# A change to a kernel

A Trainium2 kernel in raw Bass. Each change is traced through the code before it is run; then its result is given, and at the end why.

## The inputs

From the reference program:

~~~python
kernel_name = 'mk_xattn_ffn_d1_seqx_r4_f50d2b'
~~~

The reference program's inputs, by name, type and shape:

~~~text
x: float32 [8, 256, 512]
ctx_2048: float32 [8, 256, 512]
mask_Bx1x2048_fk1: float32 [8, 1, 512]
L0_xattn_Wq: float32 [256, 256]
L0_xattn_bq: float32 [256]
L0_xattn_Wk: float32 [256, 256]
L0_xattn_bk: float32 [256]
L0_xattn_Wv: float32 [256, 256]
L0_xattn_bv: float32 [256]
L0_ffn_gate_w: float32 [8, 512]
L0_ffn_w1: float32 [8, 704, 512]
L0_ffn_w2: float32 [8, 512, 352]
~~~

## The kernel

This version passes the check below. Parts that the changes do not touch are left out, as marked.

~~~python
from contextlib import ExitStack
import numpy as np
import concourse.bass as bass
from concourse import mybir
F32 = mybir.dt.float32
BF16 = mybir.dt.bfloat16
U32 = mybir.dt.uint32
I32 = mybir.dt.int32
ALU = mybir.AluOpType
ACT = mybir.ActivationFunctionType
X = mybir.AxisListType.X
B, C, T = 8, 256, 512
H, D = 16, 16
P = 128
UNITS = B * C // P
UH = P // D
NEG = 1.0e6
SCALE = 1.0 / float(np.sqrt(D))
EPS = 1e-5
E, I = 8, 352
TOKENS = B * C
CAP = TOKENS + P
ROW = T + 2
NT = 48
PAIRS = [(0, 0), (0, 1), (0, 2), (1, 0), (1, 1), (2, 0)]
# ... lines 26 to 31 stand in the diff
WN = W1N + W2N
OFFSET, EXPERT, ROWS = range(3)
WRING = 3
ICHUNKS = [(0, 128), (128, 128), (256, 96)]
FIRST, LAST = -5, UNITS + 2
CHUNKS = 6
NPAIR = 16
LEAD = 4
NSLOT = 2
NSC = 3
def has(n):
    return 0 <= n < UNITS
def half(n):
    return n % 2
# ... lines 46 to 49 left out
def rows(n):
    return slice(n * P, n * P + P)
# ... lines 52 to 60 stand in the diff
    def total(self):
        return self.step * len(self.no)
def pairs_of(n, s):
    first = LEAD + 2 * s
    if first < NPAIR:
        return [first, first + 1] if has(n + 1) else []
# ... lines 67 to 97 stand in the diff
def build(nc, x, ctxt, mask, maskc, maskd, wq, wk, wv, bq, bk, bv, gate, w1, w2, ident, ut, iotas, out):
    top = ExitStack()
    with top:
# ... lines 101 to 106 stand in the diff
        routed_d = dram("routed_d", [E * CAP + 4 * P, ROW], F32)
        keep = {}
# ... lines 109 to 111 left out
        idf = ksb("idf", [P, P], F32)
        counts = ksb("counts", [P, E], F32)
        io = ksb("io", [P, 96], F32)
        wring = ksb("wring", [P, WRING * WN], F32)
        tab = ksb("tab", [1, 3, NT], I32)
        ends = ksb("ends", [1, E], I32)
        pairi = ksb("pairi", [1, 4], I32)
        pad = ksb("pad", [P, ROW], F32)
        weights_in = [top.enter_context(nc.semaphore(f"weights_in{e}")) for e in range(E)]
        def load_expert(eng, e, chunk):
# ... lines 122 to 126 left out
            elif chunk == 4:
                eng.dma_start(wring[:, at + W1N:at + W1N + 2 * T].rearrange("p (c o) -> p c o", c=2),
                              w2[e, 0:2 * P, :].rearrange("(c p) o -> p c o", p=P)
                              ).then_inc(weights_in[e], 16)
            else:
# ... lines 132 to 141 stand in the diff
            return st.enter_context(nc.sbuf_tensor(name, shape, dt))
        def sem(name):
            return st.enter_context(nc.semaphore(name))
# ... lines 145 to 152 left out
        mall = sb("mall", [B, T])
        mrow = sb("mrow", [B, 2, T], BF16)
# ... lines 155 to 161 left out
        qkf = sb("qkf", [P, 2, 2, T])
        rest = sb("rest", [P, 2, T])
        parts = sb("parts", [P, 2, 3, T], BF16)
        qk = [sb(f"qk{i}", [P, 2, UH, T], BF16) for i in range(2)]
        qs, ks = ([t[:, side] for t in qk] for side in range(2))
        vp = [sb(f"vp{i}", [P, 4, UH, 32]) for i in range(2)]
        pr = [sb(f"pr{i}", [P, 4, T]) for i in range(2)]
        ov = sb("ov", [P, 2, T])
        mx = sb("mx", [P, 2, 32])
        mxr = sb("mxr", [32, P])
        mxt = sb("mxt", [32, 3, P], BF16)
# ... lines 173 to 181 left out
        xt = sb("xt", [P, 4, P])
# ... lines 183 to 192 left out
        before = sb("before", [P, E], BF16)
        first = sb("first", [1, E], BF16)
        junk = sb("junk", [P, 2, E])
        f = sb("f", [P, 6, E])
# ... lines 197 to 202 stand in the diff
        pos = sb("pos", [P, 2, 2], U32)
        tiles = [st.enter_context(nc.psum_tensor(f"tile{i}", [P, 2, T], F32)) for i in range(NSLOT)]
        sc = [st.enter_context(nc.psum_tensor(f"sc{i}", [P, T], F32)) for i in range(NSC)]
        pvb = st.enter_context(nc.psum_tensor("pvb", [P, T], F32))
        io_in = sem("io_in")
        mask_in = sem("mask_in")
        wq_in = sem("wq_in")
        wk_in = sem("wk_in")
# ... lines 211 to 224 stand in the diff
        pved = Count(sem("pved"), of(0, *range(8)))
        pv_out = Count(sem("pv_out"), of(0, 0, 1))
        pv_kept = [Count(sem(f"pv_kept{g}"), of(0, "g"), 16) for g in range(2)]
        x_in = [Count(sem(f"x_in{h}"), lambda n, h=h: ["x"] if has(n + 5) and half(n + 5) == h else [], 16)
                for h in range(2)]
        ctx_in = Count(sem("ctx_in"), lambda n: ["c"] if half(n) and has(n + 3) else [], 32)
        stats = Count(sem("stats"), of(5, "s", "a"))
# ... lines 232 to 243 stand in the diff
        den_in = Count(sem("den_in"), of(-1, "d"), 16)
        rec_made = Count(sem("rec_made"), of(-1, "r", "m"))
        rec_kept = Count(sem("rec_kept"), of(-1, "k"), 16)
        post_in = Count(sem("post_in"), of(-1, "p"), 32)
        rb_in = Count(sem("rb_in"), of(-1, "rb"), 16)
        post = Count(sem("post"), of(-1, "mul", "x1"))
        x1_kept = Count(sem("x1_kept"), of(-2, "x"), 16)
        stats2 = Count(sem("stats2"), of(-2, "s", "a"))
# ... lines 252 to 267 left out
        const = ((idf[:, :], ident),
                 (wv_s[:, :, :], wv.rearrange("(c p) o -> p c o", p=P)),
                 (bv_s[:, :], bv.rearrange("(o c) -> o c", o=1).broadcast_to([P, C])),
                 (mc[:, :, :], maskc),
                 (utf[:, :], ut),
                 (gate_s[:, :, :], gate.rearrange("(c p) e -> p c e", p=P)),
# ... lines 274 to 286 stand in the diff
                w = u + 3
                rows_ = slice(batch(w) * C, batch(w) * C + C)
                if (due := ready.at(u - 1, "v")) is not None:
                    sp.wait_ge(ready.sem, due)
                if (due := drained.at(u - 3, "k")) is not None:
                    sp.wait_ge(drained.sem, due)
                sp.dma_start(cin[:, parity(w)], ctxt[rows_, :].rearrange("(c p) t -> p c t", p=P)
                             ).then_inc(ctx_in.sem, 16)
                sp.dma_start(mb[:, parity(w), :], mask[batch(w):batch(w) + 1, :].broadcast_to([P, T])
                             ).then_inc(ctx_in.sem, 16)
            def load_x(u):
                w = u + 5
                if (due := normed.at(u - 2, "n")) is not None:
                    sp.wait_ge(normed.sem, due)
                sp.dma_start(xin[:, half(w), :], x[rows(w), :]).then_inc(x_in[half(w)].sem, 16)
            def stack(w, g):
                if (due := scored.at(w - 2, (4 * g + 3, 3))) is not None:
                    sp.wait_ge(scored.sem, due)
                heads = slice(4 * g, 4 * g + 4)
                sp.dma_start(qk[half(w)][0:BIAS_ROW, :, heads, :],
                             stack_d[half(w), :, :, :, heads, :].rearrange("s i d h t -> (i d) s h t")
                             ).then_inc(stacked[g].sem, 16)
                sp.dma_start(qk[half(w)][BIAS_ROW:BIAS_ROW + 1, :, heads, :],
                             mrow_d[batch(w):batch(w) + 1]).then_inc(stacked[g].sem, 16)
            def keep_split(u, side):
                w = u + 3 - side
                if (due := stacked[1].at(w - 3, "g")) is not None:
                    sp.wait_ge(stacked[1].sem, due)
                sp.wait_ge(split[side].sem, split[side].at(u, 3))
                for first, n, part in RUNS:
                    if side == 0:
                        src = parts[:, 0, part:part + 1, :].broadcast_to([P, n, T])
                    else:
                        src = parts[:, 1, 0:n, :]
                    sp.dma_start(stack_d[half(w), side, first:first + n].rearrange("i d h t -> (d h) i t"), src
                                 ).then_inc(split_kept[side].sem, 16)
# ... lines 323 to 347 left out
            def store_recip(u):
                sp.wait_ge(rec_made.sem, rec_made.at(u, "m"))
                sp.dma_start(recip_d[half(u - 1)].rearrange("h (j t) -> (h j) t", t=32), rec[:, 1, :]
                              ).then_inc(rec_kept.sem, 16)
            def load_recip(u):
                sp.wait_ge(rec_kept.sem, rec_kept.at(u, "k"))
                if (due := post.at(u - 1, "mul")) is not None:
# ... lines 355 to 362 stand in the diff
                if has(u + 5):
                    load_x(u)
                for n in (2 * u - 2, 2 * u - 1):
                    if 0 <= n < WRING * CHUNKS:
# ... lines 367 to 372 stand in the diff
                    load_product(u)
# ... lines 374 to 377 left out
                if has(u + 2):
                    sp.wait_ge(split_kept[0].sem, split_kept[0].at(u - 1, "k"))
                    sp.wait_ge(split_kept[1].sem, split_kept[1].at(u, "k"))
                    stack(u + 2, 0)
# ... lines 382 to 384 left out
                    load_recip(u)
# ... lines 386 to 399 stand in the diff
                                 ).then_inc(padded, 16)
                sp.dma_start(out[TOKENS:TOKENS + P, :], pad[:, 0:T]).then_inc(padded, 16)
            load_x(-5)
# ... lines 403 to 420 stand in the diff
                    pads()
# ... lines 422 to 425 left out
            for e in range(E):
                row = sp.value_load(padrow[0:1, e:e + 1], min_val=e * CAP, max_val=e * CAP + TOKENS)
                sp.dma_start(routed_d[bass.ds(row, P), :], pad[:, :]).then_inc(padded, 16)
            sp.wait_ge(padded, 16 * (E + 5))
        @block.gpsimd
        def _(pool):
# ... lines 432 to 436 left out
            def values_out(u):
                w = u + 1
                pool.wait_ge(const_loaded, CONST)
                pool.wait_ge(drained.sem, drained.at(u, "v"))
                if (due := pved.at(u - 1, 7)) is not None:
                    pool.wait_ge(pved.sem, due)
                pool.tensor_tensor(vp[half(w)][:, :, :, 0:D],
                                   vt[:, :, :].rearrange("p c (h d) -> p c h d", d=D),
                                   mc[:, batch(w), :].rearrange("p (c a b) -> p c a b", a=1, b=1)
                                   .broadcast_to([P, 4, UH, D]), ALU.mult).then_inc(vmade.sem, 1)
# ... lines 447 to 449 left out
                pool.wait_ge(ready.sem, ready.at(u - 1, "ranks"))
# ... lines 451 to 471 left out
            def batch_rstd(u):
                at = ln[:, half(u + 5), :]
                pool.wait_ge(stats.sem, stats.at(u, "a"))
                pool.tensor_scalar(at[:, 9:10], at[:, 7:8], EPS, None, ALU.add).then_inc(rstd.sem, 1)
                pool.wait_ge(rstd.sem, rstd.at(u, "eps"))
                pool.tensor_tensor(at[:, 8:9], at[:, 9:10], io[:, 1:2], ALU.pow).then_inc(rstd.sem, 1)
            def token_rstd(u):
# ... lines 479 to 481 left out
                pool.tensor_tensor(l2[:, 8:9], l2[:, 9:10], io[:, 1:2], ALU.pow).then_inc(rstd2.sem, 1)
            def part(u, side):
                w = u + 3 - side
                src = qkf[:, half(w), side, :]
# ... lines 486 to 493 stand in the diff
                pool.wait_ge(done.sem, done.at(u, 0))
                pool.tensor_tensor(rest[:, side, :], src, parts[:, side, 0, :], ALU.subtract
                                   ).then_inc(done.sem, 1)
                pool.wait_ge(done.sem, done.at(u, 1))
                pool.tensor_scalar(parts[:, side, 1, :], rest[:, side, :], 1.0, None, ALU.mult
                                   ).then_inc(done.sem, 1)
                pool.wait_ge(done.sem, done.at(u, 2))
# ... lines 501 to 515 left out
            batch_rstd(-5)
            batch_rstd(-4)
            pool.wait_ge(normed.sem, normed.at(-4, "n"))
            ones_of(1)
            part(-3, 0)
# ... lines 521 to 527 stand in the diff
                    token_rstd(u)
                if has(u + 1):
                    values_out(u)
# ... lines 531 to 540 left out
        def _(act):
# ... lines 542 to 547 left out
                act.wait_ge(ready.sem, ready.at(u, "xT"))
                if (due := drained.at(u - 1, "logits")) is not None:
                    act.wait_ge(drained.sem, due)
                nc.scalar.activation(xt[:, :, :], tiles[TILE_NO[u, "xT"] % NSLOT][:, 0, :]
                                     .rearrange("p (c o) -> p c o", c=4), ACT.Copy).then_inc(xt_out.sem, 1)
# ... lines 553 to 575 left out
            for dst, src, loaded in early:
# ... lines 577 to 584 stand in the diff
        @block.vector
        def _(dve):
            def batch_stats(u, step):
                w = u + 5
                if not has(w):
                    return
                at = ln[:, half(w), :]
                if step == 0:
                    dve.wait_ge(x_in[half(w)].sem, x_in[half(w)].at(u, "x"))
                    if (due := normed.at(u - 2, "n")) is not None:
                        dve.wait_ge(normed.sem, due)
                    dve.bn_stats(at[:, 0:6], xin[:, half(w), :]).then_inc(stats.sem, 1)
                if step == 1:
                    dve.wait_ge(stats.sem, stats.at(u, "s"))
                    dve.bn_aggr(at[:, 6:8], at[:, 0:6]).then_inc(stats.sem, 1)
# ... lines 600 to 642 left out
            def tile_of(u, name):
                dve.wait_ge(ready.sem, ready.at(u, name))
                return tiles[TILE_NO[u, name] % NSLOT]
            def maximum(u, j):
                w = unit_of(u, j)
                if not has(w):
                    return
# ... lines 650 to 656 stand in the diff
                    return
                t = tile_of(u, "maxT")[0:32, 0, 0:P]
                if (due := maxrows.at(u - 1, "m")) is not None:
                    dve.wait_ge(maxrows.sem, due)
                dve.tensor_copy(mxt[:, 0, :], t).then_inc(maxsplit.sem, 1)
                dve.wait_ge(maxsplit.sem, maxsplit.at(u, "p0"))
                dve.tensor_tensor(mxr[:, :], t, mxt[:, 0, :], ALU.subtract).then_inc(drained.sem, 1)
                dve.wait_ge(drained.sem, drained.at(u, "maxT"))
# ... lines 665 to 671 left out
                    dve.tensor_copy(lg[:, :], tile_of(u, "logits")[:, 0, 0:E]).then_inc(drained.sem, 1)
                if step == 1:
                    dve.wait_ge(drained.sem, drained.at(u, "logits"))
# ... lines 675 to 699 left out
                    t = tile_of(u, "ranks")
# ... lines 701 to 707 left out
                    dve.wait_ge(drained.sem, drained.at(u, "ranks"))
# ... lines 709 to 711 left out
            def projection_out(u, side):
                w = u + 3
                if not has(w):
                    return
                t = tile_of(u, "qk"[side])
                dve.wait_ge(ctx_in.sem, ctx_in.at(w - 3 - half(w), "c"))
                if (due := split[side].at(u - 2 + side, 1)) is not None:
                    dve.wait_ge(split[side].sem, due)
                dve.scalar_tensor_tensor(
                    out=qkf[:, half(w), side, :], in0=t[:, 0, :],
                    scalar=bqk[:, side, half(w):half(w) + 1], in1=mb[:, parity(w), :],
                    op0=ALU.add, op1=ALU.mult).then_inc(drained.sem, 1)
            def values_out(u):
                w = u + 1
                if not has(w):
                    return
                t = tile_of(u, "v")
                if (due := vmade.at(u - 1, "v")) is not None:
                    dve.wait_ge(vmade.sem, due)
                dve.tensor_tensor(vt[:, :, :], t[:, 0, :].rearrange("p (c o) -> p c o", c=4),
                                  bv_s[:, half(w) * P:half(w) * P + P].rearrange("p (a o) -> p a o", a=1)
                                  .broadcast_to([P, 4, P]), ALU.add).then_inc(drained.sem, 1)
# ... lines 734 to 739 stand in the diff
                token_stats(u, 1)
                values_out(u)
                maximum(u, 8)
# ... lines 743 to 748 stand in the diff
                maximum(u, 11)
                batch_stats(u, 1)
                reciprocals(u, 1)
                projection_out(u, 0)
                maximum(u, 12)
# ... lines 754 to 813 left out
            def key_parts(u):
# ... lines 815 to 824 left out
                dve.wait_ge(split[1].sem, split[1].at(u, 2))
                dve.tensor_tensor(parts[:, 1, 2, :], rest[:, 1, :], parts[:, 1, 1, :], ALU.subtract
                                  ).then_inc(split[1].sem, 1)
            dve.memset(pad[:, 0:T + 1], 0.0).then_inc(const_made, 1)
            dve.memset(ones[:, :], 1.0).then_inc(const_made, 1)
            dve.memset(before[:, :], 0.0).then_inc(const_made, 1)
            for u in (-5, -4):
                batch_stats(u, 0)
# ... lines 833 to 876 stand in the diff
            dve.tensor_copy(counts[:, :], tiles[0][:, 0, 0:E]).then_inc(counted, 1)
# ... lines 878 to 880 left out
        def _(pe):
            def slot(u, name):
                i = TILE_NO[u, name]
                if i >= NSLOT:
                    last = TILES[i - NSLOT]
                    if last[1] == "xT":
                        pe.wait_ge(xt_out.sem, xt_out.at(*last))
                    else:
                        pe.wait_ge(drained.sem, drained.at(*last))
                return tiles[i % NSLOT]
# ... lines 891 to 896 stand in the diff
                    pe.wait_ge(exped.sem, due)
                nc.tensor.matmul(sc[(32 * u + 4 * s + j) % NSC][:, :],
                                 ks[half(u)][0:ALL_ROWS, h, c * P:c * P + P],
                                 qs[half(u)][0:ALL_ROWS, h, :], start=True, stop=True
# ... lines 901 to 917 stand in the diff
                if s == 0:
                    pe.wait_ge(vmade.sem, vmade.at(u - 1, "v"))
                    if (due := pv_out.at(u - 1, 1)) is not None:
# ... lines 921 to 924 left out
                for i in range(4):
                    last = nc.tensor.matmul(pvb[32 * i:32 * i + 32, :], vp[half(u)][:, c, 4 * g + i, :],
                                            pr[s % 2][:, i, :], start=(c == 0), stop=(c == 3))
                last.then_inc(pved.sem, 1)
            def project(u, side):
                w = u + 3
                if not has(w):
                    return
                t = slot(u, "qk"[side])
                if side == 0:
                    pe.wait_ge(normed.sem, normed.at(w - 4 - half(w), "n"))
                else:
                    pe.wait_ge(ctx_in.sem, ctx_in.at(w - 3 - half(w), "c"))
                weight, source = ((wq_s, xh), (wk_s, cin))[side]
                for c in range(2):
                    last = nc.tensor.matmul(t[:, 0, :], weight[:, c, half(w) * P:half(w) * P + P],
                                            source[:, parity(w), c, :], start=(c == 0), stop=(c == 1))
                last.then_inc(ready.sem, 1)
            def values(u):
                w = u + 1
                if not has(w):
                    return
                t = slot(u, "v")
                for s in range(4):
                    for c in range(2):
                        last = nc.tensor.matmul(t[:, 0, s * P:s * P + P],
                                                cin[:, parity(w), c, s * P:s * P + P],
                                                wv_s[:, c, half(w) * P:half(w) * P + P],
                                                start=(c == 0), stop=(c == 1))
                last.then_inc(ready.sem, 1)
            def transpose_tokens(u):
# ... lines 956 to 959 left out
                for c in range(4):
                    last = nc.tensor.transpose(t[:, 0, c * P:c * P + P],
                                               xa[:, half(u), 0, c * P:c * P + P], idf[:, :])
                last.then_inc(ready.sem, 1)
            def logits(u):
                if not has(u - 2):
                    return
                pe.wait_ge(xt_out.sem, xt_out.at(u, "xT"))
                t = slot(u, "logits")
                for c in range(4):
                    last = nc.tensor.matmul(t[:, 0, 0:E], xt[:, c, :], gate_s[:, c, :],
                                            start=(c == 0), stop=(c == 3))
                last.then_inc(ready.sem, 1)
            def ranks(u):
# ... lines 974 to 989 left out
            def unit(u):
                for s in range(8):
# ... lines 992 to 1004 left out
                    if s == 7:
# ... lines 1006 to 1011 stand in the diff
                        project(u, 0)
                    if s == 4:
                        transpose_tokens(u)
                    if s == 5:
                        logits(u)
                    if s == 6:
                        transpose_maxima(u)
                    if s == 7:
                        project(u, 1)
            pe.wait_ge(wq_in, 32)
            project(-3, 0)
            pe.wait_ge(wk_in, 32)
# ... lines 1024 to 1043 stand in the diff
            pe.wait_ge(drained.sem, drained.total())
            nc.tensor.matmul(tiles[0][:, 0, 0:E], ones[:, :], before[:, :], start=True, stop=True).then_inc(counted, 1)
def experts(nc, load_expert, wring, weights_in, out, routed_d, idf, tab, ends, pairi):
    st = ExitStack()
    with st:
        def sb(name, shape, dt=F32):
            return st.enter_context(nc.sbuf_tensor(name, shape, dt))
        def sem(name):
            return st.enter_context(nc.semaphore(name))
        xl = sb("xl", [P, 2, ROW])
        xt = [sb(f"xtile{i}", [P, 4, P]) for i in range(2)]
        sg = sb("sg", [P, 2, I])
        ac = sb("ac", [P, 2, I])
        at = sb("at", [P, len(ICHUNKS), P])
# ... lines 1058 to 1064 left out
        gp = [pb(f"gp{i}") for i in range(2)]
        up = [pb(f"up{i}") for i in range(2)]
        passed = sem("passed")
        experts_in = sem("experts_in")
# ... lines 1069 to 1075 stand in the diff
        def entry(eng, row, n, top):
            return eng.value_load(tab[0:1, row, bass.ds(n, 1)], min_val=0, max_val=top)
        def pairs(eng):
            return eng.value_load(pairi[0:1, 1:2], min_val=TOKENS // P,
# ... lines 1080 to 1088 left out
        def later(n, back):
            return not isinstance(n, int) or n >= back
# ... lines 1091 to 1103 left out
        def _(dve):
            count = pairs(dve)
            def fetch(n, k):
# ... lines 1107 to 1112 stand in the diff
            def note(n, k):
                if later(n, 2):
                    dve.wait_ge(y_added, (n - 1) * 16)
                dve.wait_ge(xt_made, n + 1)
                dve.tensor_copy(metay[:, k, :], meta[:, k, 0:1]).then_inc(noted, 1)
                dve.tensor_copy(ids[:, k, :], meta[:, k, 1:2]).then_inc(noted, 1)
            def finish(n, k):
                dve.wait_ge(at_ready, n + 1)
# ... lines 1121 to 1124 left out
                dve.tensor_copy(at[0:I - 2 * P, 2, :], atp[0:I - 2 * P, 2 * P:3 * P]
                                ).then_inc(at_made, 1)
            def scale(n, k):
                dve.wait_ge(down_done, n + 2)
# ... lines 1129 to 1146 stand in the diff
            finish(last, 1)
            scale(last, 1)
        @block.scalar
        def _(act):
            count = pairs(act)
            def load(n, k):
                if later(n, 2):
                    act.wait_ge(xt_made, n - 1)
                row = entry(act, ROWS, n, E * CAP + 3 * P)
# ... lines 1156 to 1162 stand in the diff
            load(0, 0)
# ... lines 1164 to 1182 left out
        def _(pe):
            count = pairs(pe)
            def transpose_rows(n, k):
                pe.wait_ge(xl_in[k], ((n - k) // 2 + 1) * 16)
                if later(n, 1):
                    pe.wait_ge(xt_made, n)
# ... lines 1189 to 1207 stand in the diff
                    pe.wait_ge(at_made, n)
                for c, (o, w) in enumerate(ICHUNKS):
                    last = nc.tensor.transpose(atp[0:w, c * P:c * P + P], ac[:, k, o:o + w], idf[:, :])
                last.then_inc(at_ready, 1)
            def down(n, k):
                off = entry(pe, OFFSET, n, (WRING - 1) * WN)
# ... lines 1214 to 1216 left out
                for c, (o, w) in enumerate(ICHUNKS):
                    last = nc.tensor.matmul(dp[:, :], at[0:w, c, :], wring[0:w, bass.ds(off + (W1N + c * T), T)],
                                            start=(c == 0), stop=(c == len(ICHUNKS) - 1))
# ... lines 1220 to 1229 stand in the diff
            transpose_rows(0, 0)
            tiles(pe, tile, count)
            last = last_tile(pe)
            transpose_act(last, 1)
# ... lines 1234 to 1272 left out
~~~

## The check

Each version is built for the chip and then run in the instruction-level simulator with its race detector on. The run must end, and the outputs must be finite and agree with the reference within bounds. A version can fail by a data race, a semaphore race, a deadlock, NaN or inf, wrong values, a read of memory that it has not written, or a refusal by the build. The simulator fills memory that was never written with NaN and refuses most reads of bytes that still belong to an earlier tile.

## Change 1, to the kernel above

~~~diff
--- before.py
+++ after.py
@@ -26,6 +26,7 @@
 RUNS = [(0, 3, 0), (3, 2, 1), (5, 1, 2)]
 BIAS_ROW = D * len(PAIRS)
 MAX_ROW = BIAS_ROW + 1
+GROUP = 32
 RAW_ROWS = BIAS_ROW + 1
 ALL_ROWS = MAX_ROW + 3
 W1N, W2N = 4 * 2 * I, 3 * T
@@ -52,9 +53,10 @@
 class Count:
     def __init__(self, sem, events, step=1):
         self.sem, self.step, self.no = sem, step, {}
-        for n in range(FIRST, LAST + 1):
-            for name in events(n):
-                self.no[n, name] = len(self.no) + 1
+        if callable(events):
+            events = [(n, name) for n in range(FIRST, LAST + 1) for name in events(n)]
+        for event in events:
+            self.no[event] = len(self.no) + 1
     def at(self, n, name, back=0):
         no = self.no.get((n, name))
         return None if no is None or no <= back else (no - back) * self.step
@@ -67,31 +69,28 @@
     return [first - NPAIR, first - NPAIR + 1] if has(n + 2) else []
 def unit_of(n, m):
     return n + 1 if m >= LEAD else n + 2
+def fillers(n, s):
+    return ((["v"] if s == 1 and has(n + 1) else []) + (["q"] if s == 3 and has(n + 3) else [])
+            + (["xT"] if s == 4 and has(n - 2) else []) + (["logits"] if s == 5 and has(n - 2) else [])
+            + (["maxT"] if s == 6 and has(n + 1) else []) + (["k"] if s == 7 and has(n + 3) else []))
 def tile_events(n):
     ev = []
-    if n == -2:
-        return ["q", "k"] + [("max", m) for m in range(LEAD)]
-    if n == -1:
-        return ([("max", m) for m in range(LEAD, NPAIR)]
-                + ["maxT", "v", ("max", 0), ("max", 1), "q", ("max", 2), ("max", 3), "k"])
     for s in range(8):
-        max_ = [("max", m) for m in pairs_of(n, s)]
-        if s == 7:
-            ev += max_[:1] + ["ranks"] * has(n - 2) + max_[1:] + ["k"] * has(n + 3)
-            continue
-        ev += max_
-        if s == 1 and has(n + 1):
-            ev.append("v")
-        if s == 3 and has(n + 3):
-            ev.append("q")
-        if s == 4 and has(n - 2):
-            ev.append("xT")
-        if s == 5 and has(n - 2):
-            ev.append("logits")
-        if s == 6 and has(n + 1):
-            ev.append("maxT")
+        max_ = [(n, ("max", m)) for m in pairs_of(n, s)]
+        ev += max_[:1]
+        if s == 7 and has(n - 2):
+            ev.append((n, "ranks"))
+        ev += max_[1:]
+        ev += [(n, name) for name in fillers(n, s)]
+        if n == 0 and s == 0:
+            ev.append((-1, "q"))
+        if n == 0 and s == 2:
+            ev.append((-1, "k"))
     return ev
-TILES = [(n, name) for n in range(FIRST, LAST + 1) for name in tile_events(n)]
+FIRST_TILES = ([(-3, "q"), (-3, "k"), (-2, "q"), (-2, "k")] + [(-2, ("max", m)) for m in range(LEAD)]
+               + [(-1, ("max", m)) for m in range(LEAD, NPAIR)] + [(-1, "maxT"), (-1, ("max", 0)), (-1, ("max", 1)),
+               (-1, "v"), (-1, ("max", 2)), (-1, ("max", 3))])
+TILES = FIRST_TILES + [tile for n in range(LAST + 1) for tile in tile_events(n)]
 TILE_NO = {tile: i for i, tile in enumerate(TILES)}
 def step_events(n):
     return [(s, j) for s in range(8) for j in range(4)] if has(n) else []
@@ -101,6 +100,7 @@
         def dram(name, shape, dt):
             return nc.dram_tensor(name, shape, dt, kind="Internal").ap()
         stack_d = dram("stack_d", [2, 2, len(PAIRS), D, UH, T], BF16)
+        mf_d = dram("mf_d", [2, T], F32)
         mrow_d = dram("mrow_d", [B, 2, 4, T], BF16)
         pv_d = dram("pv_d", [2, 2, 4, 32, T], F32)
         recip_d = dram("recip_d", [2, UH, T], F32)
@@ -132,10 +132,10 @@
                 eng.dma_start(wring[0:I - 2 * P, at + W1N + 2 * T:at + WN], w2[e, 2 * P:I, :]
                               ).then_inc(weights_in[e], 16)
         attention(nc, load_expert, x, ctxt, mask, maskc, maskd, wq, wk, wv, bq, bk, bv, gate, ident, ut, iotas,
-                  out, stack_d, mrow_d, pv_d, recip_d, routed_d, idf, counts, io, tab, ends, pairi, pad)
+                  out, stack_d, mf_d, mrow_d, pv_d, recip_d, routed_d, idf, counts, io, tab, ends, pairi, pad)
         experts(nc, load_expert, wring, weights_in, out, routed_d, idf, tab, ends, pairi)
 def attention(nc, load_expert, x, ctxt, mask, maskc, maskd, wq, wk, wv, bq, bk, bv, gate, ident, ut, iotas,
-              out, stack_d, mrow_d, pv_d, recip_d, routed_d, idf, counts, io, tab, ends, pairi, pad):
+              out, stack_d, mf_d, mrow_d, pv_d, recip_d, routed_d, idf, counts, io, tab, ends, pairi, pad):
     st = ExitStack()
     with st:
         def sb(name, shape, dt=F32):
@@ -197,6 +197,8 @@
         fi = sb("fi", [P, 2, E], I32)
         padrow = sb("padrow", [1, E], I32)
         ge = sb("ge", [1, 3, NT * E])
+        qf = pr[0][:, :, :].rearrange("p (g s) t -> p g s t", g=2)
+        mf = ge[:, :, :].rearrange("o a b -> o (a b)")[:, 0:2 * T].rearrange("o (s t) -> o s t", s=2)
         tf = sb("tf", [1, 8, NT])
         pairf = sb("pairf", [1, 2])
         posf = sb("posf", [P, 2])
@@ -211,14 +213,16 @@
         const_loaded = sem("const_loaded")
         const_made = sem("const_made")
         mask_made = sem("mask_made")
+        mf_kept = sem("mf_kept")
+        qf_in = sem("qf_in")
         mrow_kept = sem("mrow_kept")
         ones_made = sem("ones_made")
         plan = sem("plan")
         padded = sem("padded")
         def of(ahead, *names):
             return lambda n: list(names) if has(n + ahead) else []
-        ready = Count(sem("tile_ready"), tile_events)
-        drained = Count(sem("tile_drained"), lambda n: [t for t in tile_events(n) if t != "xT"])
+        ready = Count(sem("tile_ready"), TILES)
+        drained = Count(sem("tile_drained"), [t for t in TILES if t[1] != "xT"])
         xt_out = Count(sem("xt_out"), of(-2, "xT"))
         scored = Count(sem("scored"), step_events)
         exped = Count(sem("exped"), step_events)
@@ -232,12 +236,8 @@
         rstd = Count(sem("rstd"), of(5, "eps", "pow"))
         normed = Count(sem("normed"), of(5, "n"))
         split = [Count(sem(f"split{side}"), of(3 - side, 0, 1, 2, 3)) for side in range(2)]
-        split_kept = [Count(sem(f"split_kept{side}"), lambda n, w=3 - side: ["k"] if 0 < n + w < UNITS else [], 3 * 16)
-                      for side in range(2)]
-        stacked = [Count(sem(f"stacked{g}"), lambda n, w=2 - g: ["g"] if 0 < n + w < UNITS else [], 32)
-                   for g in range(2)]
-        first_moved = [sem(f"first_moved{side}") for side in range(2)]
-        first_mask = sem("first_mask")
+        split_kept = [Count(sem(f"split_kept{side}"), of(3 - side, "k"), 3 * 16) for side in range(2)]
+        stacked = [Count(sem(f"stacked{g}"), of(2 - g, "g"), 32) for g in range(2)]
         vmade = Count(sem("vmade"), of(1, "v"))
         maxsplit = Count(sem("maxsplit"), of(1, "p0", "p1", "p2"))
         maxrows = Count(sem("maxrows"), of(1, "m"), 48)
@@ -274,13 +274,11 @@
                  (md[:, :, :], maskd))
         CONST = 16 * len(const)
         MADE = 6
-        def first_stack(eng, u, side):
-            for part in range(3):
-                eng.wait_ge(split[side].sem, split[side].at(u, (0, 2, 3)[part]))
-                for i, pair in enumerate(PAIRS):
-                    if pair[side] == part:
-                        eng.dma_start(qk[0][i * D:i * D + D, side, :, :].rearrange("d h t -> d (h t)"),
-                                      parts[:, side, part, :]).then_inc(first_moved[side], 16)
+        def heads_in(eng, heads):
+            eng.wait_ge(drained.sem, drained.at(-3, "k"))
+            for h in heads:
+                at = GROUP * (h % 4)
+                eng.dma_start(qf[at:at + D, h // 4, :, :], qkf[h::UH, 0, :, :]).then_inc(qf_in, 16)
         @block.sync
         def _(sp):
             def load_ctx(u):
@@ -355,8 +353,17 @@
                     sp.wait_ge(post.sem, due)
                 sp.dma_start(rb[:, :], recip_d[half(u - 1)].rearrange("h (o t) -> h o t", o=1)
                               .broadcast_to([UH, D, T])).then_inc(rb_in.sem, 16)
+            def keep_maxima(u):
+                w = u + 1
+                sp.wait_ge(maxsplit.sem, maxsplit.at(u, "p2"))
+                if (due := scored.at(u - 1, (7, 3))) is not None:
+                    sp.wait_ge(scored.sem, due)
+                for i in range(3):
+                    sp.dma_start(qs[half(w)][MAX_ROW + i:MAX_ROW + i + 1, :, :]
+                                 .rearrange("o h (c t) -> o (h c) t", t=P), mxt[:, i, :]
+                                 ).then_inc(maxrows.sem, 16)
             def unit(u):
-                if has(u) and has(u + 1):
+                if u and has(u + 1):
                     stack(u + 1, 1)
                 if half(u) and has(u + 3):
                     load_ctx(u)
@@ -367,6 +374,8 @@
                         load_expert(sp, n // CHUNKS, n % CHUNKS)
                 if has(u - 1):
                     store_product(u - 1, 1)
+                if u == 0:
+                    keep_split(-1, 0)
                 if has(u + 2):
                     keep_split(u, 1)
                 if has(u - 1):
@@ -386,14 +395,7 @@
                 if has(u + 3):
                     keep_split(u, 0)
                 if has(u + 1):
-                    w = u + 1
-                    sp.wait_ge(maxsplit.sem, maxsplit.at(u, "p2"))
-                    if (due := scored.at(u - 1, (7, 3))) is not None:
-                        sp.wait_ge(scored.sem, due)
-                    for i in range(3):
-                        sp.dma_start(qs[half(w)][MAX_ROW + i:MAX_ROW + i + 1, :, :]
-                                     .rearrange("o h (c t) -> o (h c) t", t=P), mxt[:, i, :]
-                                     ).then_inc(maxrows.sem, 16)
+                    keep_maxima(u)
             def pads():
                 for i in range(4):
                     sp.dma_start(routed_d[E * CAP + i * P:E * CAP + (i + 1) * P, :], pad[:, :]
@@ -403,18 +405,38 @@
             load_x(-4)
             load_ctx(-3)
             sp.wait_ge(mask_made, 2)
+            sp.dma_start(mf_d[:, :], mf[:, :, :]).then_inc(mf_kept, 16)
+            load_x(-3)
+            load_x(-2)
+            sp.wait_ge(mf_kept, 16)
+            for g in range(2):
+                sp.dma_start(qf[D::GROUP, g, :, :], mf_d.rearrange("(o s) t -> o s t", o=1).broadcast_to([4, 2, T])
+                             ).then_inc(qf_in, 16)
+            heads_in(sp, range(4))
+            sp.wait_ge(mask_made, 4)
             for side in range(2):
                 sp.dma_start(mrow_d[:, side], mrow[:, side:side + 1, :].broadcast_to([B, 4, T])
                              ).then_inc(mrow_kept, 16)
-            load_x(-3)
-            load_x(-2)
+            keep_split(-3, 0)
+            keep_split(-2, 1)
             sp.wait_ge(mrow_kept, 32)
             sp.wait_ge(ones_made, 1)
+            sp.wait_ge(split_kept[0].sem, split_kept[0].at(-3, "k"))
+            sp.wait_ge(split_kept[1].sem, split_kept[1].at(-2, "k"))
+            stack(0, 0)
+            stack(0, 1)
+            keep_split(-2, 0)
+            load_ctx(-1)
+            load_x(-1)
+            keep_split(-1, 1)
+            sp.wait_ge(ones_made, 3)
+            sp.wait_ge(split_kept[0].sem, split_kept[0].at(-2, "k"))
+            sp.wait_ge(split_kept[1].sem, split_kept[1].at(-1, "k"))
             for g in range(2):
-                sp.dma_start(qk[0][BIAS_ROW:BIAS_ROW + 1, :, 4 * g:4 * g + 4, :], mrow_d[0:1]).then_inc(first_mask, 16)
-            first_stack(sp, -3, 0)
-            keep_split(-2, 0)
-            for u in range(-1, LAST + 1):
+                sp.wait_ge(stacked[g].sem, stacked[g].at(g - 2, "g"))
+                stack(1, g)
+            keep_maxima(-1)
+            for u in range(LAST + 1):
                 unit(u)
                 if u == 1:
                     sp.wait_ge(const_made, MADE)
@@ -486,8 +508,6 @@
                 done = split[side]
                 at = u - side
                 pool.wait_ge(drained.sem, drained.at(at, "qk"[side]))
-                if w == 1:
-                    pool.wait_ge(first_moved[side], 6 * 16)
                 if (due := split_kept[side].at(u - 1, "k")) is not None:
                     pool.wait_ge(split_kept[side].sem, due)
                 pool.tensor_scalar(parts[:, side, 0, :], src, 1.0, None, ALU.mult).then_inc(done.sem, 1)
@@ -521,7 +541,11 @@
             batch_rstd(-3)
             batch_rstd(-2)
             part(-2, 0)
-            for u in range(-1, LAST + 1):
+            part(-1, 1)
+            values_out(-1)
+            batch_rstd(-1)
+            part(-1, 0)
+            for u in range(LAST + 1):
                 if has(u + 2):
                     part(u, 1)
                 if has(u - 2):
@@ -577,8 +601,7 @@
                 act.dma_start(dst, src).then_inc(loaded, 16)
             for dst, src in const:
                 act.dma_start(dst, src).then_inc(const_loaded, 16)
-            act.wait_ge(ones_made, 1)
-            first_stack(act, -2, 1)
+            heads_in(act, range(4, 8))
             act.wait_ge(const_made, MADE)
             for u in range(FIRST, LAST + 1):
                 unit(u)
@@ -650,7 +673,11 @@
                 if j == 0 and (due := ready.at(u - 1, "maxT")) is not None:
                     dve.wait_ge(ready.sem, due)
                 t = tile_of(u, ("max", j))
-                dve.tensor_reduce(mx[:, half(w), 2 * j:2 * j + 2], t[:, :, :], X, ALU.max, negate=True
+                cols = mx[:, half(w), 2 * j:2 * j + 2]
+                if w == 0:
+                    at = 4 * (4 * (j // 8) + 2 - 2 * (j % 2)) + j % 8 // 2
+                    cols = mx[:, 0, at:at + 5:4]
+                dve.tensor_reduce(cols, t[:, :, :], X, ALU.max, negate=True
                                   ).then_inc(drained.sem, 1)
             def split_maxima(u):
                 if not has(u + 1):
@@ -734,6 +761,8 @@
             def unit(u):
                 maximum(u, 4)
                 maximum(u, 5)
+                if u == 0:
+                    projection_out(-1, 0)
                 maximum(u, 6)
                 token_stats(u, 0)
                 maximum(u, 7)
@@ -743,6 +772,8 @@
                 token_normalize(u, 0)
                 maximum(u, 9)
                 token_normalize(u, 1)
+                if u == 0:
+                    projection_out(-1, 1)
                 maximum(u, 10)
                 batch_stats(u, 0)
                 reciprocals(u, 0)
@@ -833,44 +864,47 @@
                 batch_stats(u, 1)
             normalize(-5)
             normalize(-4)
-            dve.wait_ge(mask_in, 16)
-            dve.tensor_copy(mrow[:, 0, :], mall[:, :]).then_inc(mask_made, 1)
-            dve.tensor_scalar(mrow[:, 1, :], mall[:, :], 1.0, NEG / SCALE, ALU.subtract, ALU.mult
-                              ).then_inc(mask_made, 1)
             dve.wait_ge(io_in, 16)
             dve.tensor_copy(first[:, :], io[0:1, 16:24]).then_inc(const_made, 1)
             dve.tensor_scalar(pad[:, T + 1:T + 2], io[:, 0:1], float(TOKENS), None, ALU.add
                               ).then_inc(const_made, 1)
+            dve.wait_ge(mask_in, 16)
+            dve.tensor_copy(mf[:, 0, :], mall[0:1, :]).then_inc(mask_made, 1)
+            dve.tensor_scalar(mf[:, 1, :], mall[0:1, :], 1.0, NEG / SCALE, ALU.subtract, ALU.mult
+                              ).then_inc(mask_made, 1)
             dve.wait_ge(wq_in, 32)
             projection_out(-3, 0)
             dve.wait_ge(wk_in, 32)
             projection_out(-3, 1)
+            dve.tensor_copy(mrow[:, 0, :], mall[:, :]).then_inc(mask_made, 1)
+            dve.tensor_scalar(mrow[:, 1, :], mall[:, :], 1.0, NEG / SCALE, ALU.subtract, ALU.mult
+                              ).then_inc(mask_made, 1)
             key_parts(-2)
+            projection_out(-2, 0)
+            projection_out(-2, 1)
+            for j in range(LEAD):
+                maximum(-2, j)
+            for u in (-3, -2):
+                batch_stats(u, 0)
+                batch_stats(u, 1)
             dve.wait_ge(const_loaded, CONST)
             dve.tensor_copy(upper[:, :], utf[:, :]).then_inc(const_made, 1)
             dve.wait_ge(const_made, MADE)
-            projection_out(-2, 0)
-            projection_out(-2, 1)
-            for u in (-3, -2):
-                batch_stats(u, 0)
-                batch_stats(u, 1)
+            for j in range(LEAD, 8):
+                maximum(-1, j)
             normalize(-3)
-            for j in range(LEAD):
-                maximum(-2, j)
             normalize(-2)
-            for j in range(LEAD, NPAIR):
+            for j in range(8, NPAIR):
                 maximum(-1, j)
             split_maxima(-1)
-            values_out(-1)
             maximum(-1, 0)
             maximum(-1, 1)
-            projection_out(-1, 0)
+            values_out(-1)
             maximum(-1, 2)
+            maximum(-1, 3)
             batch_stats(-1, 0)
-            maximum(-1, 3)
             batch_stats(-1, 1)
             normalize(-1)
-            projection_out(-1, 1)
             for u in range(LAST + 1):
                 unit(u)
             dve.wait_ge(counted, 1)
@@ -891,6 +925,8 @@
             def scores(u, s, j):
                 g, c = s // 4, s % 4
                 h = 4 * g + j
+                if u == 0 and c == 0 and j == 0:
+                    pe.wait_ge(stacked[g].sem, stacked[g].at(g - 2, "g"))
                 if s == 0 and j == 0:
                     pe.wait_ge(maxrows.sem, maxrows.at(u - 1, "m"))
                 if (due := exped.at(u, (s, j), back=NSC)) is not None:
@@ -901,17 +937,22 @@
                                  ).then_inc(scored.sem, 1)
             def raw_scores(u, m):
                 w = unit_of(u, m)
-                if m == 0 and w == 0:
-                    pe.wait_ge(first_mask, 32)
-                    pe.wait_ge(first_moved[0], 6 * 16)
-                    pe.wait_ge(first_moved[1], 6 * 16)
-                if m % 8 == 0 and w:
+                if m % 8 == 0:
                     pe.wait_ge(stacked[m // 8].sem, stacked[m // 8].at(u, "g"))
                 t = slot(u, ("max", m))
                 for i in range(2):
                     h, c = (2 * m + i) // 4, (2 * m + i) % 4
                     last = nc.tensor.matmul(t[:, i, :], qs[half(w)][0:RAW_ROWS, h, c * P:c * P + P],
                                             ks[half(w)][0:RAW_ROWS, h, :], start=True, stop=True)
+                last.then_inc(ready.sem, 1)
+            def first_raw(u, m):
+                t = slot(u, ("max", m))
+                g, c, j = m // 8, m % 8 // 2, 2 - 2 * (m % 2)
+                for i in range(2):
+                    at = GROUP * (j + i)
+                    both = qf[at:at + D + 1, g, :, :]
+                    last = nc.tensor.matmul(t[:, i, :], both[:, 0, c * P:c * P + P], both[:, 1, :],
+                                            start=True, stop=True)
                 last.then_inc(ready.sem, 1)
             def product(u, s):
                 g, c = s // 4, s % 4
@@ -1006,6 +1047,10 @@
                         ranks(u)
                     for m in todo[1:]:
                         raw_scores(u, m)
+                    if u == 0 and s == 0:
+                        project(-1, 0)
+                    if u == 0 and s == 2:
+                        project(-1, 1)
                     if s == 1:
                         values(u)
                     if s == 3:
@@ -1024,20 +1069,20 @@
             project(-3, 1)
             project(-2, 0)
             project(-2, 1)
+            pe.wait_ge(qf_in, 10 * 16)
             for m in range(LEAD):
-                raw_scores(-2, m)
+                first_raw(-2, m)
             for m in range(LEAD, NPAIR):
-                raw_scores(-1, m)
+                first_raw(-1, m)
+            pe.wait_ge(const_loaded, CONST)
             pe.wait_ge(const_made, MADE)
             pe.wait_ge(ones_made, 4)
             transpose_maxima(-1)
-            values(-1)
             raw_scores(-1, 0)
             raw_scores(-1, 1)
-            project(-1, 0)
+            values(-1)
             raw_scores(-1, 2)
             raw_scores(-1, 3)
-            project(-1, 1)
             for u in range(LAST + 1):
                 unit(u)
             pe.wait_ge(summed.sem, summed.total())
@@ -1069,7 +1114,8 @@
         xl_in = [sem(f"xl_in{k}") for k in range(2)]
         xt_ready, xt_made = sem("xt_ready"), sem("xt_made")
         copied = sem("copied")
-        up_done, silu_done, act_done = sem("up_done"), sem("silu_done"), sem("act_done")
+        gate_done, up_done = sem("gate_done"), sem("up_done")
+        silu_done, act_done = sem("silu_done"), sem("act_done")
         at_ready, at_made = sem("at_ready"), sem("at_made")
         down_done, y_made, y_added, noted = sem("down_done"), sem("y_made"), sem("y_added"), sem("noted")
         block = st.enter_context(nc.Block())
@@ -1107,6 +1153,7 @@
                 dve.wait_ge(xt_ready, n + 1)
                 if later(n, 2):
                     dve.wait_ge(up_done, n - 1)
+                    dve.wait_ge(noted, (n - 1) * 2)
                 dve.tensor_copy(xt[k][:, :, :], xtp[:, :].rearrange("p (c o) -> p c o", c=4)
                                 ).then_inc(copied, 1)
                 dve.tensor_copy(meta[:, k, :], xl[:, k, T:T + 2]).then_inc(xt_made, 1)
@@ -1129,18 +1176,21 @@
                 dve.wait_ge(noted, (n + 1) * 2)
                 dve.tensor_scalar(y[:, k, :], dp[:, :], metay[:, k, 0:1], None, ALU.mult
                                   ).then_inc(y_made, 1)
+            def multiply(n, k):
+                dve.wait_ge(silu_done, n + 1)
+                dve.wait_ge(up_done, n + 1)
+                if later(n, 2):
+                    dve.wait_ge(at_ready, n - 1)
+                dve.tensor_tensor(ac[:, k, :], sg[:, k, :], up[k][:, 0:I], ALU.mult).then_inc(act_done, 1)
             def tile(n, k):
                 prev = not (isinstance(n, int) and n == 0)
                 if prev:
                     finish(n - 1, 1 - k)
                 fetch(n + 1, 1 - k)
+                multiply(n, k)
                 if prev:
                     scale(n - 1, 1 - k)
                 note(n, k)
-                dve.wait_ge(silu_done, n + 1)
-                if later(n, 2):
-                    dve.wait_ge(at_ready, n - 1)
-                dve.tensor_tensor(ac[:, k, :], sg[:, k, :], up[k][:, 0:I], ALU.mult).then_inc(act_done, 1)
             fetch(0, 0)
             tiles(dve, tile, count)
             last = last_tile(dve)
@@ -1156,7 +1206,7 @@
                 act.dma_start(xl[:, k, :], routed_d[bass.ds(row, P), :]).then_inc(xl_in[k], 16)
             def tile(n, k):
                 load(n + 2, k)
-                act.wait_ge(up_done, n + 1)
+                act.wait_ge(gate_done, n + 1)
                 if later(n, 2):
                     act.wait_ge(act_done, n - 1)
                 nc.scalar.activation(sg[:, k, :], gp[k][:, 0:I], ACT.Silu).then_inc(silu_done, 1)
@@ -1189,19 +1239,21 @@
                 for c in range(4):
                     last = nc.tensor.transpose(xtp[:, c * P:c * P + P], xl[:, k, c * P:c * P + P], idf[:, :])
                 last.then_inc(xt_ready, 1)
-            def gate_up(n, k):
+            def project(k, off, dst, o, done):
+                for c in range(4):
+                    last = nc.tensor.matmul(dst[:, 0:I], xt[k][:, c, :],
+                                            wring[:, bass.ds(off + (c * 2 * I + o), I)],
+                                            start=(c == 0), stop=(c == 3))
+                last.then_inc(done, 1)
+            def gate(n, k):
                 expert = entry(pe, EXPERT, n, E - 1)
                 off = entry(pe, OFFSET, n, (WRING - 1) * WN)
                 pe.wait_ge(experts_in, expert + 1)
                 pe.wait_ge(xt_made, n + 1)
                 if later(n, 2):
                     pe.wait_ge(act_done, n - 1)
-                for dst, o in ((gp[k], 0), (up[k], I)):
-                    for c in range(4):
-                        last = nc.tensor.matmul(dst[:, 0:I], xt[k][:, c, :],
-                                                wring[:, bass.ds(off + (c * 2 * I + o), I)],
-                                                start=(c == 0), stop=(c == 3))
-                last.then_inc(up_done, 1)
+                project(k, off, gp[k], 0, gate_done)
+                return off
             def transpose_act(n, k):
                 pe.wait_ge(act_done, n + 1)
                 if later(n, 1):
@@ -1220,10 +1272,11 @@
                 last.then_inc(down_done, 1)
             def tile(n, k):
                 prev = not (isinstance(n, int) and n == 0)
-                gate_up(n, k)
+                off = gate(n, k)
                 if prev:
                     transpose_act(n - 1, 1 - k)
                 transpose_rows(n + 1, 1 - k)
+                project(k, off, up[k], I, up_done)
                 if prev:
                     down(n - 1, 1 - k)
             pe.sem_inc(down_done, 1)
~~~

### Trace

1. The hunks in order.
- Constants: `GROUP = 32`.
- `Count` takes a callable or a list.
- Tile list: `fillers`, `tile_events`, `FIRST_TILES`, `TILES`. Tiles (-1,"q") and (-1,"k") move into unit 0.
- DRAM `mf_d` [2,512]; views `qf` on `pr[0]` and `mf` on `ge`; semaphores `mf_kept`, `qf_in`.
- `ready`/`drained` use lists; `split_kept` and `stacked` now count unit 0; `first_moved` and `first_mask` go.
- `heads_in` replaces `first_stack`; SP gets `keep_maxima`, a new prologue, and a loop from 0.
- Pool: the -1 unit is unrolled, with `part(-1, 0)` last.
- ACT calls `heads_in(act, range(4, 8))`.
- DVE: strided `cols` for w == 0, a reordered prologue, `projection_out(-1, ·)` in unit 0.
- PE: `first_raw`, stacked waits, moved `project(-1, ·)`.
- Experts: `gate_done`, `gate`/`project` split, `multiply` moved, a `noted` wait.

2. Do PE and DVE visit tiles in list order? `FIRST_TILES` has indices 0-3 for q,k,q,k; 4-7 max0-3; 8-19 max4-15; 20 maxT; 21,22 max0,1; 23 v; 24,25 max2,3. PE issues the four projections, 16 `first_raw`, `transpose_maxima(-1)`, raw 0,1, `values(-1)`, raw 2,3. DVE drains in that same order, with `split_maxima(-1)` as maxT.
Unit 0: 4,5,(-1,q),6,7,v,8,9,(-1,k),10,11,q,12..15,0,1,maxT,2,3,k. PE puts `project(-1, 0)` after s=0's maxima and `project(-1, 1)` after s=2's. DVE has `projection_out(-1, 0)` between 5 and 6, and side 1 between 9 and 10. All agree; from n=1 on, `fillers` reproduces the old order, ranks included.

3. `qf` shapes. `pr[0]` [128,4,512] becomes [128,2,2,512]. Head h lies on partitions d*8+h of `qkf`, so `qkf[h::UH, 0, :, :]` is 16 rows of [2,512]; the destination `qf[at:at+D, h // 4, :, :]` matches, at = 0,32,64,96. `qf[D::GROUP, g]` is partitions 16,48,80,112, four rows against `broadcast_to([4, 2, T])`. These are DMAs whose partitions step through dim 0 alone. `mf` needs 1024 of `ge`'s 1152 floats. `mf_d[:, :]` [2,512] against `mf` [1,2,512] differs in shape with equal element count; the unchanged `mxt[:, i, :]` DMA, [32,128] into [1,32,128], has the same kind of mismatch and builds.

4. Does `first_raw` read only written rows? It reads at..at+16: sixteen head rows and one mask row. `qf_in` is raised by 2 mask, 4 SP and 4 ACT DMAs, 160 in all; PE waits `10 * 16`, so nothing is read early. Side 0 gets the mask and side 1 the scaled mask-1, the same roles as `mrow`. Batch 0 is `mall[0:1]`, right for unit 0. Operands start at 0,32,64,96 with 17 rows, starts the Trainium skill (TensorE page) names as legal row positions.

5. Could different row tiles collide in one PSUM bank? The Trainium skill (PSUM page) warns of two TensorE writes from different row tiles into one bank. Even m has j=2, rows 64 and 96, and tile index 4,6,... so slot 0; odd m has rows 0 and 32 in slot 1. Each bank therefore keeps one row tile throughout, and `slot` also waits on the drain of index i-2. No collision.

6. Column mapping. `mx` column is 4h+c. `first_raw` m=0: g=0,c=0, heads 2,3, columns 8,12; DVE at=8, columns 8,12. m=7: c=3, heads 0,1, columns 3,7; at=3. m=15: g=1,c=3, heads 4,5, columns 19,23; at=4*4+3=19. m=14: 27,31, inside 32. All 32 are covered once, so the later transpose finds no unwritten column.

7. Aliasing. `pr[0]` is next written by exp of unit 0, behind `scored`, which PE raises after every `first_raw`; matmuls complete in program order. `qkf[:, 0]` is rewritten by `projection_out(-1, ·)`, reached by DVE only after `ready` of `first_raw`, itself after `qf_in`. Pool's and DVE's reads are covered by `split[side].at(u - 2 + side, 1)`: (-3,1) and (-2,1). `ge` as a plan table comes far later in that chain.

8. `stacked` and `split_kept` counts. `stacked[0]` starts at n=-2, `stacked[1]` at n=-1. `stack(0, g)` is event g-2; SP waits `stacked[g].at(g - 2, "g")`=32 before `stack(1, g)`, so a wait for 32 cannot be met by the later pair. `raw_scores(-1, 0)` needs `stacked[0]` 64, `raw_scores(0, 8)` needs `stacked[1]` 64; both stacks are in the prologue, and unit 0 skips `stack(1, 1)` through `if u and`. `stack(2, 0)` waits `scored` (0,(3,3)), which lies past PE's 64. `keep_split(-1, 0)` has w=2 and waits `stacked[1]` (-1); `stacked[0]` was waited for by SP. `keep_split(-2, 0)` follows Pool's wait on `split_kept[0]` (-3), and side 1 likewise on (-2).

9. `ones_made`: SP waits 1 before `stack(0, ·)` and 3 before `stack(1, ·)`; `ones_of`'s body is left out. Pool's order closes it anyway for qk[1]: `ones_of(1)` precedes `part(-2, 0)`, on whose output the stack depends. How the four counts divide is not visible; the waits for qk[0] are no weaker than before.

10. Is there a cycle in the prologue? `batch_rstd(-3)` now needs `batch_stats(-3)`, behind `maximum(-2, 3)`, behind `qf_in`. The SP half follows `mask_made` 2, `normed` (-5),(-4) and `drained` (-3,k); ACT's follows only the last. None needs the blocked Pool. Pool then runs `part(-2, 0)` and `part(-1, 1)`, so SP reaches `stack(1, ·)`; `load_x(-1)` needs `normed` (-3), on DVE before max8. PE then passes raw 0,1 and `values(-1)`; Pool makes `vmade` and `batch_rstd(-1)` before it blocks in `part(-1, 0)` on (-1,"q"). That is drained in unit 0 s=0, whose scores need `maxrows` from `keep_maxima(-1)`, already issued. `part(0, 1)` needs (-1,"k") from s=2; `stack(2, 0)` is needed only at s=6. No cycle.

11. Would `normalize(-1)` want (-1,"q")? Its body is left out. It writes unit 4's half of `xh[:, 0]`, whose last reader is unit 1, tile (-2,"q"); the hazard asks for nothing later. `project(-1, 0)` needs `normed` (-2), done. `load_ctx(-1)` fills parity 1, unused until then.

12. Constants. `const_made` still gets six: three memsets, `first`, pad, `upper`. `mask_made` reaches 2 for `mf` and 4 for `mrow`, and SP waits each value before the matching DMA. PE's `const_loaded` wait precedes the first use of `idf` and `wv_s`; DVE waits it before `values_out`.

13. Experts, tile 0: gate(0), rows(1), up(0). DVE: fetch(1) on `xt_ready` 2, multiply(0) on `silu_done` 1 and `up_done` 1. Tile n: PE gate(n), act(n-1) on `act_done` n, rows(n+1), up(n), down(n-1) on `at_made` from finish(n-1). DVE: finish, fetch(n+1) waiting `up_done` n and `noted` 2n, both from tile n-1, then multiply, scale on `down_done` n+1, note. Silu reads `gp[k]` while PE fills `up[k]`, separate PSUM tensors. Reuse of both at n waits `act_done` n-1. `ac[k]` waits `at_ready` n-1. The final finish/scale follow multiply(last). Nothing open here.

14. Weighing: tile order, counts, aliasing and deadlock all close. Left-out bodies (`ones_of`, `normalize`) and builder acceptance of the stepped slices carry the remaining risk. The riskiest new access is `first_raw` reading `qf` over `pr[0]`; `pe.wait_ge(qf_in, 10 * 16)` closes it before, and `scored` after. The forecast is a pass.

Verdict before the run: it passes the check (chance of passing: 82 in 100).

### Result

The version passed the check. It also gave the right result on a Trainium2 chip.

## Why change 1 passed

A near version failed with a semaphore race:

~~~text
SemaphoreRace: SP (I-115) waits for semaphore $141 stacked1 >= 32, which can be met by SP (I-88) (incremented it to 32) and also by SP (I-107) (incremented it to 64): on hardware the wait may pass after either.
~~~

From that version to this one:

~~~diff
--- before.py
+++ after.py
@@ -433,6 +433,7 @@
             sp.wait_ge(split_kept[0].sem, split_kept[0].at(-2, "k"))
             sp.wait_ge(split_kept[1].sem, split_kept[1].at(-1, "k"))
-            stack(1, 0)
-            stack(1, 1)
+            for g in range(2):
+                sp.wait_ge(stacked[g].sem, stacked[g].at(g - 2, "g"))
+                stack(1, g)
             keep_maxima(-1)
             for u in range(LAST + 1):
~~~

The easiest place to break is the pair of `stacked` semaphores. Each `stack` call raises one by 32, through two DMAs of 16. `stack(0, g)` and `stack(1, g)` are both issued by SP in the prologue, and `stacked[1]` has its event (-1, "g") at 32 and (0, "g") at 64. `keep_split(-1, 0)` has w = 2 and waits `stacked[1].at(-1, "g")`, which is 32, before it overwrites the `stack_d` half that `stack(0, 1)` reads.

What keeps this right is `sp.wait_ge(stacked[g].sem, stacked[g].at(g - 2, "g"))` ahead of each `stack(1, g)`: the second pair is not issued until the first pair has brought the semaphore to 32.

The near version issued `stack(1, 0)` and `stack(1, 1)` with no such wait. Its message names `stacked1 >= 32`, met by I-88 (to 32) and by I-107 (to 64). These are likely the last DMAs of `stack(0, 1)` and `stack(1, 1)`, and I-115 is likely the wait in `keep_split(-1, 0)`; the message gives ids, not lines.

The rule comes from the message, and the Trainium skill on DMA agrees: two DMAs in flight on one semaphore can satisfy a wait early, and issue order is not completion order. Damage from the near version on a chip: not run.

The trace in hindsight. Step 8 decided it: it computes 32 for `stacked[g].at(g - 2, "g")`, places that wait before `stack(1, g)`, and concludes that "a wait for 32 cannot be met by the later pair". The near version's message reports exactly that case. Step 8 also names `keep_split(-1, 0)` as a waiter on `stacked[1]` (-1).



Step 9 rests on the left-out body of `ones_of`, and step 11 on the left-out body of `normalize` and the unprinted `parity`. The pass settles for this run that their waits suffice, and that the build accepts the stepped slices and the `mf_d` copy whose shapes differ, the doubts left in steps 3 and 14.

To carry over. When a change makes one queue issue two groups of DMAs on the same counting semaphore, look for a wait on the first group's full count before the second group is issued; otherwise a later wait for that count can be met by either.
